# A change to a kernel

A Trainium2 kernel in raw Bass. Each change is traced through the code before it is run; then its result is given, and at the end why.

## The inputs

From the reference program:

~~~python
kernel_name = 'mk_vit_tower_postln_d4_tok_img1024_r4_0de6cd'
~~~

The reference program's inputs, by name, type and shape:

~~~text
x: float32 [32, 3, 96, 96]
L0_tok_W: float32 [256, 768]
L0_tok_b: float32 [256]
L0_tok_cls_token: float32 [1, 1, 256]
L0_tok_pos_embedding: float32 [1, 37, 256]
L0_attn_Wq: float32 [256, 256]
L0_attn_Wk: float32 [256, 256]
L0_attn_Wv: float32 [256, 256]
L0_attn_Wout: float32 [256, 256]
L0_attn_bout: float32 [256]
L0_ffn_Wr: float32 [256, 8]
L0_ffn_Wg: float32 [8, 256, 512]
L0_ffn_Wu: float32 [8, 256, 512]
L0_ffn_Wd: float32 [8, 512, 256]
L1_attn_splat_positions: float32 [64, 256]
L1_attn_splat_log_scales: float32 [64]
L1_attn_splat_amplitudes: float32 [64]
L1_attn_Wv: float32 [256, 256]
L1_attn_Wo: float32 [256, 256]
L1_ffn_w_gate: float32 [16, 256]
L1_ffn_w1_e: float32 [16, 128, 256]
L1_ffn_w3_e: float32 [16, 128, 256]
L1_ffn_w2_e: float32 [16, 256, 128]
L1_ffn_w1_s: float32 [256, 256]
L1_ffn_w3_s: float32 [256, 256]
L1_ffn_w2_s: float32 [256, 256]
L2_attn_Wq: float32 [256, 256]
L2_attn_Wk: float32 [256, 256]
L2_attn_Wv: float32 [256, 256]
L2_attn_Wf1: float32 [256, 32]
L2_attn_Wf2: float32 [32, 512]
L2_attn_Wg1: float32 [256, 32]
L2_attn_Wg2: float32 [32, 256]
L2_attn_Wo: float32 [256, 256]
L2_attn_norm_w: float32 [256]
L2_ffn_w_gate: int32 [768, 256]
L2_ffn_w_up: int32 [768, 256]
L2_ffn_w_down: int32 [256, 768]
L3_attn_Wqkv_w: float32 [768, 256]
L3_attn_Wqkv_b: float32 [768]
L3_attn_conv_w: float32 [256, 256, 3]
L3_attn_conv_b: float32 [256]
L3_attn_out_w: float32 [256, 256]
L3_attn_out_b: float32 [256]
L3_ffn_r1_w: float32 [128, 262]
L3_ffn_r1_b: float32 [128]
L3_ffn_r2_w: float32 [32, 128]
L3_ffn_w_up: float32 [32, 1024, 256]
L3_ffn_w_down: float32 [32, 256, 512]
L3_ffn_a_up: float32 [16, 256, 256]
L3_ffn_a_down: float32 [16, 256, 128]
~~~

## The kernel

This version passes the check below. Parts that the changes do not touch are left out, as marked.

~~~python
from contextlib import ExitStack
import numpy as np
import concourse.bass as bass
from concourse import mybir
F32 = mybir.dt.float32
I32 = mybir.dt.int32
U32 = mybir.dt.uint32
ALU = mybir.AluOpType
ACT = mybir.ActivationFunctionType
AX = mybir.AxisListType.X
P = 128
B = 32
T = 37
SP = 64
D = 256
KD = D // P
NG = 4
GI = B // NG
GN = GI * T
NT = B * T
# ... lines 21 to 31 left out
NJ = sum(b * n for _, b, n, _ in BLOCKS) + T % 2
NR = sum(max(0, min(b, T - c)) for _, b, _, _ in BLOCKS for c in range(b, T, 2 * b)) + T
# ... lines 34 to 36 left out
def build_constants():
    parts = {}
# ... lines 39 to 58 left out
    parts["right"] = np.stack([valid & (t >= c) & (t <= t_) for lv, t_, c in rights], 1)
    parts["pick_right"] = np.stack([valid & (t == t_) for lv, t_, c in rights], 1)
    parts["head_mean"] = (r[:, None] // 32 == r[None, :] // 32) / 32.0
    parts["pair_mask"] = mask
    parts["head_rows"] = r[:, None] // HD == np.arange(8)[None, :]
    parts["pair_rows"] = r[:, None] // SP == np.arange(2 * HD)[None, :] // HD
    parts["not_before"] = -1.0 * (r[:, None] >= r[None, :])
    parts["slot_base"] = np.broadcast_to(SP * np.arange(32), (P, 32))
# ... lines 67 to 72 stand in the diff
    out = []
    for name, a in parts.items():
        a = np.asarray(a, np.float32)
        CONST[name] = (at, a.shape[1])
        at += a.shape[1]
        out.append(a)
    return np.ascontiguousarray(np.concatenate(out, 1))
CONSTS = build_constants()
def bcast(ap, at, n):
    dims = list(ap.ap)
    return bass.AP(ap.tensor, ap.offset, dims[:at + 1] + [[0, n]] + dims[at + 1:])
def tower(nc, inp, out, scratch):
    ctx = ExitStack()
    with ctx:
        def sb(name, shape, dt=F32):
            return ctx.enter_context(nc.sbuf_tensor(name, shape, dt))
        def sem(name):
            return ctx.enter_context(nc.semaphore(name))
        hP = sb("hP", [P, KD, B, SP])
        acc = sb("acc", [P, KD, NT])
        xc = sb("xc", [P, KD, NT])
# ... lines 94 to 99 left out
        spare = sb("spare", [P, SPARE])
# ... lines 101 to 103 left out
        def const(name):
            at, n = CONST[name]
            return cst[:, at:at + n]
# ... lines 107 to 114 left out
        def hgroup(k, g):
            return hP[:, k, g * GI:(g + 1) * GI, 0:T]
# ... lines 117 to 120 left out
        def compact(ap):
            return ap.rearrange("q (a t) -> q a t", t=T)
# ... lines 123 to 137 left out
        def dve_then(ins):
            steps["dve"] += 1
            ins.then_inc(dve_step, 1)
            nc.vector.wait_ge(dve_step, steps["dve"])
# ... lines 142 to 150 left out
        def ln_pe(layer):
            pe = nc.tensor
            if layer % 2:
                pe.wait_ge(ffn_acc, FFN_END[layer])
            else:
                pe.wait_ge(res_ready, RES_END[layer])
# ... lines 157 to 161 left out
            for g in range(NG):
                pe.wait_ge(sq_ready, NG * LN_AT[layer] + g + 1)
# ... lines 164 to 167 left out
        def ln_dve(layer):
            v = nc.vector
            for g in range(NG):
                n = NG * LN_AT[layer] + g + 1
                sl = slice(g * GN, (g + 1) * GN)
                v.wait_ge(mean_ready, n)
                v.tensor_tensor(xc[:, :, sl], acc[:, :, sl], bcast(PS[:, g, 0:GN], 0, KD),
                                ALU.subtract).then_inc(xc_ready, 1)
            for g in range(NG):
                n = NG * LN_AT[layer] + g + 1
                sl = slice(g * GN, (g + 1) * GN)
# ... lines 179 to 185 stand in the diff
                ins.then_inc(h_ready, 1)
        def ln_act(layer):
            a = nc.scalar
            for g in range(NG):
                n = NG * LN_AT[layer] + g + 1
                sl = slice(g * GN, (g + 1) * GN)
                a.wait_ge(xc_ready, n)
                a.activation(acc[:, :, sl], xc[:, :, sl], ACT.Square).then_inc(sq_ready, 1)
# ... lines 194 to 199 left out
            for g in range(NG):
                sl = slice(g * GN, (g + 1) * GN)
                a.activation(rs[:, sl], rs[:, sl], ACT.Exp, scale=-0.5).then_inc(rstd_ready, 1)
        def per(ap, n):
            return bass.AP(ap.tensor, ap.offset, list(ap.ap) + [[0, n]])
        def start_sync():
            nc.sync.dma_start(cst[:, :], inp["consts"]).then_inc(cst_loaded, 16)
# ... lines 207 to 239 left out
        def tok_dve():
# ... lines 241 to 246 left out
            for g in range(NG):
                v.wait_ge(tok_ready, g + 1)
                for c in range(KD):
                    hg = hP[:, c, g * GI:(g + 1) * GI, :]
                    v.tensor_copy(hg[:, :, 0:1], bcast(tok_pos[:, c, 0:1], 0, GI))
                    ins = v.tensor_tensor(hg[:, :, 1:T], PS[:, 2 * g + c, 0:GT].rearrange("q (a t) -> q a t", a=GI),
# ... lines 253 to 265 left out
        def project_dve(bias):
            v = nc.vector
            for g in range(NG):
                proj_count["n"] += 1
                v.wait_ge(proj_ready, proj_count["n"])
                for c in range(KD):
                    ins = v.scalar_tensor_tensor(out=compact(acc[:, c, g * GN:(g + 1) * GN]),
# ... lines 273 to 275 left out
        HN = 4 * T
# ... lines 277 to 291 left out
        shifted = sem("shifted")
# ... lines 293 to 318 left out
        CHUNK, CHUNK_BANK, CHUNK_PREV, CHUNK_READ = {}, {}, {}, {}
# ... lines 320 to 474 left out
        def attention_act(m, bias):
# ... lines 476 to 479 left out
            def evacuate_turned(n):
# ... lines 481 to 483 left out
                src = PS[:, 4:6, :].rearrange("q b (m i t) -> q (b m) i t", m=4, i=2)
                a.activation(pt_s, src[:, :, :, 0:T], ACT.Copy).then_inc(pt_ready, 1)
            def evacuate_heads(kind, j):
                key = (m, kind, j)
                a.wait_ge(chunk_ready, CHUNK[key] + 1)
                src = PS[:, CHUNK_BANK[key], 0:2 * HN].rearrange("q (c i t) -> q c i t", c=2, i=4)
                if kind == "k":
                    if j >= 2:
                        await_keys(a, m, j - 2)
                    dst, scale, b = kt_s[:, j % 2].rearrange("q i c t -> q c i t"), 1.0, 2
                else:
                    dst = q_s[:, :, j * HN:(j + 1) * HN].rearrange("q c (i t) -> q c i t", i=4)
                    scale, b = 0.25, 0 if kind == "q" else 4
                if bias is None:
                    a.activation(dst, src, ACT.Identity, bias=zcol[:, 0:1], scale=scale).then_inc(heads_read, 1)
                else:
                    a.activation(dst[:, 0], src[:, 0], ACT.Identity, bias=bias[:, b:b + 1], scale=scale)
                    a.activation(dst[:, 1], src[:, 1], ACT.Identity, bias=bias[:, b + 1:b + 2],
                                 scale=scale).then_inc(heads_read, 1)
# ... lines 503 to 535 left out
        def attention_dve(m, vbias, obias):
            v = nc.vector
            def shift(n):
                src = PS[:, 2 * (n % 2):2 * (n % 2) + 2, 0:8 * T].rearrange("q b (h j) -> q b h j", h=8)
# ... lines 540 to 563 left out
            def evacuate_values(j):
# ... lines 565 to 567 left out
                for e in range(2):
                    rws = slice(e * SP, (e + 1) * SP)
                    mine = vbias[rws].rearrange("q (m e d) -> q e m d", m=8, e=2)[:, e]
                    ins = v.tensor_tensor(vbd[rws, j % 4, :, :, e * HD:(e + 1) * HD],
# ... lines 572 to 574 left out
            def residual(j):
                v.wait_ge(chunk_ready, CHUNK[m, "o", j] + 1)
                for c in range(KD):
                    ins = v.scalar_tensor_tensor(out=acc[:, c, j * HN:(j + 1) * HN].rearrange("q (i t) -> q i t", i=4),
# ... lines 579 to 666 left out
        def ffn_pe(n, weights_ready):
# ... lines 668 to 671 left out
            def body(i, first):
                base = FFN_STEP[n] + i * S
                ogs = FFN_OG[n] + i * 2 * NG
                def out_product(x, step, ogs):
                    s, g, u = order[x]
                    pe.wait_ge(ffn_hid, step + 1)
                    if u == 0 and not (isinstance(ogs, int) and ogs + s * NG + g < 2):
                        pe.wait_ge(ffn_out, ogs + s * NG + g - 1)
                    for c in range(KD):
                        at = u * UNIT + 4 * P + c * P
                        mm = pe.matmul(PS[:, 4 + 2 * (g % 2) + c, 0:GN], ring[:, s, at:at + P], hact[:, x % 2, :],
                                       start=(u == 0), stop=(u == U - 1))
                    mm.then_inc(ffn_down, 1)
                for x, (s, g, u) in enumerate(order):
                    step = base + x
                    if g == 0 and u == 0:
                        weights_ready(pe)
                    if not (isinstance(step, int) and step < 2):
                        pe.wait_ge(ffn_hid, step - 1)
                    for b in range(2):
                        for k in range(KD):
                            at = u * UNIT + (2 * b + k) * P
                            mm = pe.matmul(PS[:, 2 * (x % 2) + b, 0:GN], ring[:, s, at:at + P], hgroup(k, g),
                                           start=(k == 0), stop=(k == KD - 1))
                    mm.then_inc(ffn_up, 1)
                    if x:
                        out_product(x - 1, step - 1, ogs)
                    elif not first:
                        out_product(S - 1, step - 1, ogs - 2 * NG)
                body.last = lambda: out_product(S - 1, FFN_STEP[n] + FFN[n][0] // 2 * S - 1,
                                                FFN_END[n] - 2 * NG)
            ffn_loop(pe, n, body)
            body.last()
        def ffn_act(n):
            a = nc.scalar
            order = ffn_order(n)
            def body(i, first):
                for x in range(len(order)):
                    step = FFN_STEP[n] + i * len(order) + x
                    a.wait_ge(ffn_up, step + 1)
                    if not (isinstance(step, int) and step < 2):
                        a.wait_ge(ffn_hid, step - 1)
                    a.activation(sg[:, x % 2, :], PS[:, 2 * (x % 2), 0:GN], ACT.Silu).then_inc(ffn_sg, 1)
# ... lines 715 to 720 left out
        def ffn_dve(n):
# ... lines 722 to 726 left out
            def body(i, first):
                def hidden(x):
                    step = FFN_STEP[n] + i * S + x
                    v.wait_ge(ffn_sg, step + 1)
                    if not (isinstance(step, int) and step < 2):
                        v.wait_ge(ffn_down, step - 1)
                    v.tensor_tensor(hact[:, x % 2, :], sg[:, x % 2, :], PS[:, 2 * (x % 2) + 1, 0:GN],
                                    ALU.mult).then_inc(ffn_hid, 1)
                def add_output(s, g, i, peeled):
                    og = FFN_OG[n] + i * 2 * NG + s * NG + g
                    sl = slice(g * GN, (g + 1) * GN)
                    v.wait_ge(ffn_down, FFN_STEP[n] + i * S + (s * NG + g + 1) * U)
                    if not (isinstance(og, int) and og < 2):
                        v.wait_ge(ffn_acc, og - 1)
                    src = PS[:, 4 + 2 * (g % 2):6 + 2 * (g % 2), 0:GN]
                    if s:
                        v.wait_ge(ffn_acc, og - 3)
                    v.tensor_tensor(tmp[:, g % 2], src, acc[:, :, sl], ALU.add).then_inc(ffn_out, 1)
                    v.wait_ge(ffn_out, og + 1)
                    v.tensor_copy(acc[:, :, sl], tmp[:, g % 2]).then_inc(ffn_acc, 1)
                for x, (s, g, u) in enumerate(order):
                    hidden(x)
                    if u == 0:
                        if x:
                            add_output(*order[x - 1][:2], i, first)
                        elif not first:
                            add_output(1, NG - 1, i - 1, False)
                body.last = lambda: add_output(1, NG - 1, E // 2 - 1, False)
# ... lines 755 to 786 left out
        TILES = [(i, min(P, NT - i * P)) for i in range((NT + P - 1) // P)]
        NTL = len(TILES)
        HALVES = (TILES[0:NTL // 2], TILES[NTL // 2:])
        NBLK = 2 * NT // P + 8
        router_dve, router_pe, router_act = sem("router_dve"), sem("router_pe"), sem("router_act")
        ROUTE = {name: n + 1 for names in (
            ("psum_zeroed", "shifted", "marked", "experts", "indices", "spread0", "scale0", "spread1", "scale1"),
            ("logits", "prefixes", "turned_back"), ("exponentials", "root0", "out0", "root1", "out1"))
            for n, name in enumerate(names)}
        ROUTE_END = {"dve": 9, "pe": 3, "act": 5}
        (r_x_ready, r_x_evac, xe_ready, ex_up, ex_sg_ready, ex_hid, ex_down, ex_out) = [sem("r_" + x) for x in (
            "x_ready", "x_evac", "turned_rows", "expert_up", "expert_gate", "expert_hidden", "expert_down", "expert_evac")]
        ex_x_ready, ex_turned, ex_turned_evac = sem("r_expert_x"), sem("r_expert_turned"), sem("r_expert_turn_evac")
        ex_full = [sem("r_expert_loaded%d" % x) for x in range(4)]
# ... lines 801 to 808 stand in the diff
        W1 = D + 4
        X1 = b1(NTL * W1).rearrange("q (i n) -> q i n", i=NTL)
        x1 = X1[:, :, 0:D]
        at1 = b1(2 * NTL).bitcast(U32).rearrange("q (k i) -> q k i", k=2)
# ... lines 813 to 835 left out
        def block1_sync():
            sp = nc.sync
            sp.dma_start(gate_w[:, :], inp["gates"]).then_inc(gate_loaded, 16)
            splat_loads()
            sp.wait_ge(router_dve, ROUTE["experts"])
            def weights(b):
# ... lines 842 to 844 left out
                src = inp["ffn0"][bass.ds(e, 1)].rearrange("a q n -> q (a n)")
                sp.dma_start(w1s[b % 4], src).then_inc(ex_full[b % 4], 16)
# ... lines 847 to 849 left out
            for x, (lo, hi) in enumerate(XG):
                src = inp["paired"][lo * P:hi * P, :].rearrange("(b q) d -> q b d", q=P)
# ... lines 852 to 856 left out
        def load_outputs(y, blocks):
            sp = nc.sync
            for p in range(2):
                sp.wait_ge(ye_scattered[p], 16 * blocks // 2)
            for h, tiles in enumerate(HALVES):
                full = [i for i, n in tiles if n == P]
                for k in range(2):
                    rws = inp["outputs"][k * NT + full[0] * P:k * NT + (full[-1] + 1) * P, :]
                    sp.dma_start(y[k][:, full[0]:full[-1] + 1, :],
                                 rws.rearrange("(i q) d -> q i d", q=P)).then_inc(y_loaded[h], 16)
                    for i, n in tiles:
                        if n < P:
                            rws = inp["outputs"][k * NT + i * P:k * NT + i * P + n, :]
                            sp.dma_start(y[k][0:n, i, :], rws).then_inc(y_loaded[h], 16)
        def outputs_loaded(h, layer):
            return y_loaded[h], (layer + 1) * 16 * 2 * (1 + sum(n < P for i, n in HALVES[h]))
        def scatter_outputs_pool(blocks, n0, to, ye):
            po = nc.gpsimd
            for b in range(blocks):
                po.wait_ge(ex_out, n0 + b + 1)
                po.indirect_dma_start(inp["outputs"], bass.IndirectOffsetOnAxis(ap=to[:, b:b + 1], axis=0),
                                      ye[:, b % 2, :], None, bounds_check=2 * NT - 1,
                                      oob_is_err=False).then_inc(ye_scattered[b % 2], 16)
        def address_outputs_dve(tail, mine, to, to_i):
            v = nc.vector
            dve_then(v.tensor_tensor(to[:, 0], tail[:, :, 1], mine, ALU.not_equal))
            dve_then(v.scalar_tensor_tensor(out=to[:, 1], in0=to[:, 0], scalar=float(NT), in1=tail[:, :, 0], op0=ALU.mult,
                                            op1=ALU.add))
            dve_then(v.tensor_scalar(to_i, to[:, 1], UNUSED, None, ALU.add))
# ... lines 886 to 958 left out
        def block1_act():
            a = nc.scalar
            for i, n in TILES:
                a.wait_ge(r_x_ready, i + 1)
                a.activation(x1[0:n, i, :], PS[0:n, i % 7, 0:D], ACT.Identity, bias=zcol[0:n, 0:1],
                             scale=0.5).then_inc(r_x_evac, 1)
# ... lines 965 to 980 left out
        def block1_pool():
# ... lines 982 to 984 left out
            for i, n in TILES:
                for k in range(2):
                    po.indirect_dma_start(inp["paired"], bass.IndirectOffsetOnAxis(ap=at1[0:n, k, i:i + 1], axis=0),
                                          X1[0:n, i, :], None, bounds_check=NBLK * P - 1,
                                          oob_is_err=False).then_inc(rows_scattered, 16)
            scatter_outputs_pool(NBLK, 0, to1_i, ye1)
        def scale_rows_act(h, tiles, X, c, route):
# ... lines 992 to 997 left out
            for i, n in tiles:
                ins = a.activation(X[:, i, :], X[:, i, :], ACT.Identity, bias=shift[:, i - lo:i - lo + 1],
                                   scale=spread[:, i - lo:i - lo + 1])
# ... lines 1001 to 1019 left out
        def normalize_rows(h, tiles, X, bn, c, gathered, at, weights, ready):
            v = nc.vector
            v.wait_ge(*gathered)
            lo, m = tiles[0][0], len(tiles)
            for k in range(2):
                for i, n in tiles:
                    ins = v.scalar_tensor_tensor(out=X[:, i, :], in0=at[k][:, i, :], scalar=weights[:, k, i:i + 1],
                                                 in1=X[:, i, :], op0=ALU.mult, op1=ALU.add)
                dve_then(ins)
            for i, n in tiles:
                ins = v.bn_stats(bn[:, i, :], X[:, i, :])
            dve_then(ins)
            even, odd = [bn[:, lo:lo + m, 3 * x:3 * x + 3] for x in range(2)]
            apart, mean, spread = [c[:, 3 * h + x, 0:m] for x in range(3)]
            v.tensor_tensor(apart, even[:, :, 1], odd[:, :, 1], ALU.subtract)
            v.tensor_tensor(mean, even[:, :, 1], odd[:, :, 1], ALU.add)
            dve_then(v.tensor_tensor(spread, even[:, :, 2], odd[:, :, 2], ALU.add))
            v.tensor_scalar(mean, mean, 0.5, None, ALU.mult)
            dve_then(v.tensor_tensor(apart, apart, apart, ALU.mult))
            v.scalar_tensor_tensor(out=spread, in0=apart, scalar=D / 4.0, in1=spread, op0=ALU.mult,
                                   op1=ALU.add).then_inc(router_dve, 1)
            v.wait_ge(router_act, ready)
            for i, n in tiles:
                ins = v.tensor_scalar(X[:, i, :], X[:, i, :], mean[:, i - lo:i - lo + 1],
                                      spread[:, i - lo:i - lo + 1], ALU.subtract, ALU.mult)
            ins.then_inc(router_dve, 1)
# ... lines 1046 to 1091 left out
            v.tensor_copy(X1[:, :, D], const("token_no"))
# ... lines 1093 to 1203 left out
        def block2_pe():
# ... lines 1205 to 1246 left out
            def outputs(p):
# ... lines 1248 to 1270 left out
        def block2_act():
# ... lines 1272 to 1298 left out
            def outputs(p):
# ... lines 1300 to 1302 left out
                a.activation(sp_on[:, p % 2, :], PS[:, 6 + p % 2, 0:D], ACT.Identity, bias=zcol[:, 0:1],
                             scale=sp_rec[:, p:p + 1]).then_inc(sp_out_ready, 1)
# ... lines 1305 to 1311 left out
        def block2_dve():
# ... lines 1313 to 1340 left out
            def residual(p):
                v.wait_ge(sp_turned, p + 1)
                src = PS[:, p % 4, 0:2 * P].rearrange("q (k i t) -> q k i t", k=KD, i=2)[:, :, :, 0:T]
# ... lines 1344 to 1355 left out
        NBA = NBLK + NB3
# ... lines 1357 to 1395 left out
        def block3_sync():
# ... lines 1397 to 1400 left out
            def weights(b):
# ... lines 1402 to 1404 left out
                src = inp["ffn1"][bass.ds(e, 1)].rearrange("a q n -> q (a n)")
# ... lines 1406 to 1409 left out
            for x, (lo, hi) in enumerate(XG3):
                src = inp["grouped"][lo * P:hi * P, :].rearrange("(b q) d -> q b d", q=P)
# ... lines 1412 to 1511 left out
        def block3_act():
# ... lines 1513 to 1530 left out
            def first(b):
                a.wait_ge(ex_down, NBLK + b + 1)
                a.wait_ge(ye_scattered[b % 2], 16 * ((NBLK + b) // 2))
                a.activation(ye3[:, b % 2, :], PS[:, 4, 0:D], ACT.Identity, bias=zcol[:, 0:1],
                             scale=ws3[:, b, 0:1]).then_inc(ex_first, 1)
# ... lines 1536 to 1546 left out
        def block3_pool():
# ... lines 1548 to 1550 left out
            for i, n in TILES:
                for k in range(2):
                    po.indirect_dma_start(inp["grouped"], bass.IndirectOffsetOnAxis(ap=at3[0:n, k, i:i + 1], axis=0),
                                          X3[0:n, i, :], None, bounds_check=NB3 * P - 1,
                                          oob_is_err=False).then_inc(rows_scattered, 16)
            scatter_outputs_pool(NB3, NBLK, to3_i, ye3)
        def block3_dve():
# ... lines 1558 to 1613 left out
            v.tensor_copy(X3[:, :, D + 16], const("token_no"))
# ... lines 1615 to 1653 left out
            def add_experts(b):
                v.wait_ge(ex_first, b + 1)
                for u in range(1, O3):
                    ins = v.scalar_tensor_tensor(out=ye3[:, b % 2, :], in0=PS[:, 4 + u // 2, u % 2 * D:(u % 2 + 1) * D],
# ... lines 1658 to 1714 left out
        def pool_then(ins):
            steps["pool"] += 1
            ins.then_inc(pool_step, 1)
            nc.gpsimd.wait_ge(pool_step, steps["pool"])
# ... lines 1719 to 1746 left out
        def block4_pe():
# ... lines 1748 to 1881 left out
            def outputs(q):
# ... lines 1883 to 1928 left out
        def block4_act():
# ... lines 1930 to 1999 left out
            def outputs(q):
# ... lines 2001 to 2039 left out
        def block4_pool():
# ... lines 2041 to 2076 left out
            def add_levels(dst, src, then):
                pool_then(po.tensor_copy(dst[:, :, 0:T], src[:, :, NR - T:NR]))
                at = 0
                for _, b, _, full in BLOCKS:
                    if full:
                        out_ = blocks(dst, b, full, 2 * b, b)
                        ins = po.tensor_tensor(out_, out_, src[:, :, at:at + full * b].rearrange(
# ... lines 2084 to 2103 left out
            def outputs(q):
# ... lines 2105 to 2131 left out
        def block4_dve():
# ... lines 2133 to 2169 left out
            def pairs(q):
                if q:
                    v.wait_ge(gs_o2, q)
                for i in range(2):
                    v.wait_ge(gs_b, 2 * q + i + 1)
                    src = PS[0:NJ, 4 * i:4 * i + 2, 0:4 * NR].rearrange("q b (h t) -> q b h t", h=4)
                    v.tensor_tensor(gs_B[0:NJ, i], src, bcast(bcast(const("pair_mask")[0:NJ, :], 0, 4), 0, 2),
                                    ALU.mult).then_inc(gs_bm, 1)
            def masked(n, i):
                v.wait_ge(gs_at, 4 * n + 4)
                v.wait_ge(gs_slots, 2 * n)
                src = PS[0:NJ, 4:8, 2 * i * NR:2 * (i + 1) * NR].rearrange("q b (c t) -> q b c t", c=2)
# ... lines 2182 to 2217 left out
            for g in range(NG):
                v.wait_ge(gs_rstd, g + 1)
                sl = slice(g * GN, (g + 1) * GN)
                for c in range(KD):
                    ins = v.scalar_tensor_tensor(out=agroup(c, g), in0=agroup(c, g), scalar=gs_nw[:, c:c + 1],
# ... lines 2223 to 2258 left out
        def block6_sync():
            nc.sync.wait_ge(h_ready, NG * 6)
            nc.sync.dma_start(wA[:, 0:w6.at - D], inp["attn3"]).then_inc(wA_loaded, 16)
            nc.sync.dma_start(a6_vb, inp["v_bias"].broadcast_to([P, D])).then_inc(wA_loaded, 16)
# ... lines 2263 to 2288 left out
        NPAIR = E7 // 2
# ... lines 2290 to 2294 left out
        r2 = w7(E7)
        r1b = w7(1)
        r7_end = w7.at
        r1m, r1z, r1s = [w7(P) for _ in range(3)]
# ... lines 2299 to 2305 stand in the diff
        def overlay():
            c = carve(arena, AR)
            c(front)
            return c
        o1 = overlay()
        statT = o1(NT)
        scoreT, wk0, wk1 = [o1(NT) for _ in range(3)]
        small = [o1(NTL * E7).rearrange("q (i e) -> q i e", i=NTL) for _ in range(12)]
        m8_7 = o1(NTL * 8).rearrange("q (i e) -> q i e", i=NTL)
        bn7 = o1(NTL * 6).rearrange("q (i e) -> q i e", i=NTL)
        stat = o1(NTL * 5).rearrange("q (i e) -> q i e", i=NTL)
        c7 = o1(6 * NTL).rearrange("q (x i) -> q x i", x=6)
        m8T, dg7, room7 = o1(8), o1(E7), o1(E7)
        marks, sums7, reset7 = [o1(2 * E7 * NTL).rearrange("q (j e i) -> q j e i", j=2, e=E7) for _ in range(3)]
# ... lines 2320 to 2326 stand in the diff
        ye = o2(2 * D).rearrange("q (s n) -> q s n", s=2)
        ex_w3 = o2(RING)
        ad_w2 = o2(2 * UNIT).rearrange("q (s n) -> q s n", s=2)
        assert o1.at <= o2.at - RING - 2 * UNIT
# ... lines 2331 to 2337 stand in the diff
        r_h1p, r_h1, xe_act, xe_dve = [sem("r_" + x) for x in (
            "hidden_ready", "gelu_ready", "turned_rows_act", "turned_rows_dve")]
        ex_down_full = [sem("r_expert_down_loaded%d" % x) for x in range(4)]
        ad = carve(spare, SPARE)
        ad_w = ad(2 * UNIT).rearrange("q (s n) -> q s n", s=2)
        ad_sg, ad_h = [ad(2 * P).rearrange("q (s n) -> q s n", s=2) for _ in range(2)]
        ad_up = sem("adapter_up")
        ad_gate = sem("adapter_gate")
        ad_hid = sem("adapter_hidden")
        DEEP = 4
# ... lines 2348 to 2355 left out
        def ex_loop(eng, body):
            body(0)
            with eng.Fori(1, NPAIR // DEEP) as i:
                body(i)
        def late(J, n):
            return not isinstance(J, int) or J >= n
        def block7_sync():
            sp = nc.sync
            sp.wait_ge(h_ready, NG * 6)
            sp.dma_start(wA[:, r7_at:r7_end], inp["router"]).then_inc(gate_loaded, 16)
            for dst, row in ((r1m, 0), (r1z, 5)):
                sp.dma_start(dst, inp["router_stats"][row:row + 1, :].broadcast_to([P, P])).then_inc(gate_loaded, 16)
            sp.dma_start(r1s[0:5, :], inp["router_stats"][0:5, :]).then_inc(gate_loaded, 16)
            def pair_up(K):
                if K >= DEEP:
                    sp.wait_ge(ex_up, NBA + K - DEEP + 1)
                for b in range(2):
                    src = inp["experts"][2 * K + b]
                    sp.dma_start(ex_wu[(2 * K + b) % 8], src[:, 0:UPW]).then_inc(ex_full[K % DEEP], 16)
            def pair_down(K):
                if K >= DEEP:
                    sp.wait_ge(ex_down, NBA + 2 * (K - DEEP) + 2)
                sp.dma_start(ad_ws[K % DEEP], inp["ffn3"][K]).then_inc(ex_down_full[K % DEEP], 16)
# ... lines 2379 to 2387 stand in the diff
            sp.wait_ge(res_ready, RES_END[6])
            pair_up(1)
            pair_down(1)
            sp.wait_ge(router_pe, ROUTER["logits"])
            for K in (2, 3):
                pair_up(K)
                pair_down(K)
            sp.wait_ge(rows_scattered, 3 * 16 * 2 * NTL)
            src = inp["rows"].rearrange("(j q) d -> q j d", q=P)
            for x in range(4):
                sp.dma_start(xg[:, 4 * x:4 * x + 4], src[:, 4 * x:4 * x + 4]).then_inc(xg_loaded[x], 16)
# ... lines 2399 to 2409 stand in the diff
                rws = out_rows[full[0] * P:(full[-1] + 1) * P, :].rearrange("(i q) d -> q i d", q=P)
                sp.dma_start(rws, X[:, full[0]:full[-1] + 1]).then_inc(all_stored, 16)
                for i, n in tiles:
                    if n < P:
                        sp.dma_start(out_rows[i * P:i * P + n, :], X[0:n, i, :]).then_inc(all_stored, 16)
            sp.wait_ge(all_stored, 16 * 3)
        def flat(banks, n):
            return [(b, min(512, n - 512 * j)) for j, b in enumerate(banks)]
# ... lines 2418 to 2424 stand in the diff
                for k in range(KD):
                    mm = pe.transpose(PS[0:n, i % 8, k * P:(k + 1) * P], xc[:, k, i * P:i * P + n], ident)
                mm.then_inc(r_x_ready, 1)
            pe.wait_ge(r_x_evac, 2 * NTL + NTL)
            pe.wait_ge(router_dve, ROUTER["zeros_marked"])
            pe.wait_ge(gate_loaded, 16 + 64)
            for g in range(NG):
                sl = slice(g * GN, (g + 1) * GN)
# ... lines 2433 to 2436 left out
            pe.wait_ge(router_dve, ROUTER["stats"])
# ... lines 2438 to 2440 left out
            pe.wait_ge(router_dve, ROUTER["stats_copied"])
            for g in range(NG):
                sl = slice(g * GN, (g + 1) * GN)
                pe.matmul(PS[:, 4 + g, 0:GN], r1s[0:5, :], statT[0:5, sl], start=False, stop=True).then_inc(r_h1p, 1)
            pe.wait_ge(r_h1, NG)
            pe.wait_ge(router_dve, ROUTER["psum_zeroed"])
# ... lines 2447 to 2449 left out
            pe.wait_ge(router_dve, ROUTER["scores"])
# ... lines 2451 to 2453 left out
            pe.wait_ge(router_dve, ROUTER["threshold"])
            pe.matmul(PS[:, 4, 0:E7], const("ones")[0:E7, :], dg7[0:E7], start=True, stop=True).then_inc(router_pe, 1)
            pe.wait_ge(router_dve, ROUTER["marked"])
# ... lines 2457 to 2461 left out
            pe.matmul(PS[:, 7, 0:E7], const("ones"), sums7[:, 0, :, NTL - 1], start=True, stop=True).then_inc(router_pe, 1)
# ... lines 2463 to 2518 left out
            def body(i):
                for z in range(DEEP):
                    J = DEEP * i + z
                    prior = (z + DEEP - 1) % DEEP
                    pe.wait_ge(ex_x_ready, NBA + J + 1)
                    if late(J, 2):
                        pe.wait_ge(ex_hid, NBA + J - 1)
                    up(z, 0, J, i)
                    if late(J, 1):
                        turn_hidden(prior % 2, J - 1)
                    up(z, 1, J, i)
                    adapter_up(z, J, i)
                    if late(J, 1):
                        down(prior, J - 1)
# ... lines 2533 to 2535 left out
        def block7_act():
# ... lines 2537 to 2540 left out
                    a.wait_ge(router_dve, ROUTER["last_tile_zeroed"])
# ... lines 2542 to 2544 left out
            a.activation(c7[:, 2:4, :], c7[:, 2:4, :], ACT.Sqrt).then_inc(router_act, 1)
            for g in range(NG):
                a.wait_ge(r_h1p, g + 1)
                a.activation(h1[:, g * GN:(g + 1) * GN], PS[:, 4 + g, 0:GN], ACT.Gelu, bias=r1b).then_inc(r_h1, 1)
            a.wait_ge(router_dve, ROUTER["shifted"])
            a.activation(small[0], small[0], ACT.Exp).then_inc(router_act, 1)
            for x in range(0, NPAIR // 2, 2):
                a.wait_ge(xe_ready, NBA + x + 1)
                a.activation(xe[:, x * 512:(x + 1) * 512], PS[:, x, :], ACT.Copy).then_inc(xe_act, 1)
            def evacuate_turned(y, J):
                a.wait_ge(ex_turned, J + 1)
                if not isinstance(J, int) or J >= 1:
                    a.wait_ge(ex_down, NBA + 2 * J)
                a.activation(ex_hT[:, y, :], PS[:, 4 + y, :], ACT.Copy).then_inc(ex_turned_evac, 1)
            def body(i):
                for z in range(DEEP):
                    J, y = DEEP * i + z, z % 2
                    if late(J, 1):
                        evacuate_turned(1 - y, J - 1)
                    a.wait_ge(ex_up, NBA + J + 1)
                    if late(J, 2):
                        a.wait_ge(ex_hid, NBA + J - 1)
                    a.activation(ex_sg[:, y, :], PS[:, 2 * y, :], ACT.Silu).then_inc(ex_sg_ready, 1)
                    a.wait_ge(ad_up, J + 1)
                    if late(J, 2):
                        a.wait_ge(ad_hid, J - 1)
                    a.activation(ad_sg[:, y, :], PS[:, 6 + y, 256:256 + P], ACT.Silu).then_inc(ad_gate, 1)
            ex_loop(a, body)
            evacuate_turned(1, NPAIR - 1)
            for h in range(2):
                cols = c7[:, 3 * h + 2, 0:len(HALVES[h])]
                a.wait_ge(router_dve, ROUTER["spread%d" % h])
                act_then(a.activation(cols, cols, ACT.Ln, scale=1.0 / D, bias=epscol[:, 0:1]))
                a.activation(cols, cols, ACT.Exp, scale=-0.5).then_inc(router_act, 1)
        def block7_pool():
            po = nc.gpsimd
            po.wait_ge(router_dve, ROUTER["indices"])
# ... lines 2582 to 2621 stand in the diff
            for i, n in TILES:
                v.wait_ge(r_x_evac, 2 * NTL + i + 1)
                ins = v.bn_stats(bn7[:, i, :], X[:, i, :])
            dve_then(ins)
            even, odd = [bn7[:, :, 3 * x:3 * x + 3] for x in range(2)]
            v.tensor_tensor(c7[:, 0, :], even[:, :, 1], odd[:, :, 1], ALU.subtract)
            v.tensor_tensor(c7[:, 1, :], even[:, :, 1], odd[:, :, 1], ALU.add)
# ... lines 2629 to 2636 left out
            v.tensor_scalar(c7[:, 2, :], c7[:, 2, :], 1.0 / (D - 1), None, ALU.mult).then_inc(router_dve, 1)
            v.tensor_reduce(stat[:, :, 2], X, AX, ALU.min)
            v.tensor_reduce(stat[:, :, 3], X, AX, ALU.max)
            v.wait_ge(router_act, ROUTER["roots"])
            v.tensor_copy(stat[:, :, 1], c7[:, 2, :])
            v.tensor_copy(stat[:, :, 4], c7[:, 3, :]).then_inc(router_dve, 1)
            v.memset(reset7, 1.0)
            v.wait_ge(router_pe, ROUTER["stats_turned"])
# ... lines 2645 to 2647 left out
            v.wait_ge(router_dve, ROUTER["stats_copied"])
            v.memset(PS[:, 0, :], 0.0).then_inc(router_dve, 1)
            dve_then(v.memset(reset7[:, :, :, 0:1], 0.0))
            v.wait_ge(router_pe, ROUTER["logits"])
            lg = PS[:, 0, 0:NTL * E7].rearrange("q (i e) -> q i e", i=NTL)
            pr, score, weight, sel, gt, eq, pre, rst, t8, kept, slot, rank = small
            dve_then(v.tensor_reduce(c7[:, 0, :], lg, AX, ALU.max))
            v.tensor_tensor(pr, lg, per(c7[:, 0, :], E7), ALU.subtract).then_inc(router_dve, 1)
            v.wait_ge(router_act, ROUTER["exponentials"])
# ... lines 2657 to 2681 left out
            v.wait_ge(router_pe, ROUTER["threshold_spread"])
# ... lines 2683 to 2688 left out
            v.wait_ge(router_pe, ROUTER["prefixes"])
# ... lines 2690 to 2695 left out
            v.tensor_tensor(slot, slot, bcast(const("slot_base"), 0, NTL), ALU.add)
            dve_then(v.tensor_tensor(turned(kept), turned(eq), marks[:, 0], ALU.add))
            flat2 = lambda x: x.rearrange("q i e -> q (i e)")
            dve_then(v.tensor_tensor_scan(flat2(rank), flat2(rst), flat2(kept), 0.0, ALU.mult, ALU.add))
            v.tensor_reduce(c7[:, 0, :], kept, AX, ALU.add)
            dve_then(v.tensor_tensor(rank, rank, kept, ALU.mult))
            for k in range(2):
                v.scalar_tensor_tensor(out=gt, in0=rank, scalar=k + 1.0, in1=slot, op0=ALU.is_equal, op1=ALU.mult)
                dve_then(v.scalar_tensor_tensor(out=t8, in0=rank, scalar=k + 1.0, in1=weight, op0=ALU.is_equal,
                                                op1=ALU.mult))
# ... lines 2706 to 2722 stand in the diff
                    J, y = DEEP * i + z, z % 2
                    v.wait_ge(ex_sg_ready, NBA + J + 1)
                    if late(J, 2):
                        v.wait_ge(ex_turned, J - 1)
                    v.tensor_tensor(ex_h[:, y, :], ex_sg[:, y, :], PS[:, 2 * y + 1, :], ALU.mult).then_inc(ex_hid, 1)
                    v.wait_ge(ad_gate, J + 1)
                    if late(J, 2):
                        v.wait_ge(ex_down, NBA + 2 * J - 2)
                    v.scalar_tensor_tensor(out=ad_h[:, y, :], in0=ad_sg[:, y, :], scalar=0.05,
                                           in1=PS[:, 6 + y, 256 + P:256 + 2 * P], op0=ALU.mult,
                                           op1=ALU.mult).then_inc(ad_hid, 1)
                    if late(J, 1):
                        evacuate(1 - y, J - 1)
# ... lines 2736 to 2742 stand in the diff
            tok_sync()
            block0_loads()
            block1_sync()
            block3_sync()
# ... lines 2747 to 2795 left out
def rows(w):
# ... lines 2797 to 2807 left out
def lay_out(i):
# ... lines 2809 to 2845 left out
    return {k: np.ascontiguousarray(v) for k, v in a.items()}
def kernel(**inputs):
    import concourse.bacc as bacc
    from concourse.bass_utils import run_bass_kernel_spmd
    arrays = {f"in_{k}": v for k, v in lay_out({k: np.asarray(v) for k, v in inputs.items()}).items()}
    nc = bacc.Bacc("TRN2", target_bir_lowering=False, num_devices=1)
    inp = {k[3:]: nc.dram_tensor(k, v.shape, mybir.dt.from_np(v.dtype), kind="ExternalInput").ap()
# ... lines 2853 to 2859 stand in the diff
    tower(nc, inp, out, scratch)
    r = run_bass_kernel_spmd(nc, [arrays], core_ids=[0])
    return r.results[0]["out"]
~~~

## The check

Each version is built for the chip and then run in the instruction-level simulator with its race detector on. The run must end, and the outputs must be finite and agree with the reference within bounds. A version can fail by a data race, a semaphore race, a deadlock, NaN or inf, wrong values, a read of memory that it has not written, or a refusal by the build. The simulator fills memory that was never written with NaN and refuses most reads of bytes that still belong to an earlier tile.

## Change 1, to the kernel above

~~~diff
--- before.py
+++ after.py
@@ -67,6 +67,7 @@
     parts["block_edge"] = np.broadcast_to(P * np.arange(10), (P, 10))
     parts["block_no"] = np.broadcast_to(np.arange(2 * B * T // P + 8), (P, 2 * B * T // P + 8))
     parts["token_no"] = P * np.arange(10)[None, :] + r[:, None] - UNUSED
+    parts["pair_slot"] = SP * (2 * np.arange(16)[None, :] + r[:, None] // SP)
     parts["tail"] = np.stack([r < B * T % P, -3.0 * (r >= B * T % P)], 1)
     parts["tril4"] = np.broadcast_to((np.arange(4)[None, :] < np.arange(4)[:, None]).reshape(1, 16), (P, 16))
     at = 0
@@ -179,7 +180,7 @@
                 v.wait_ge(xc_ready, n)
                 v.wait_ge(rstd_ready, n)
                 for k in range(KD):
-                    if layer in (0, 2):
+                    if layer in (0, 2, 6):
                         ins = v.tensor_tensor(xc[:, k, sl], xc[:, k, sl], rs[:, sl], ALU.mult)
                     else:
                         ins = v.tensor_tensor(hgroup(k, g), compact(xc[:, k, sl]), compact(rs[:, sl]), ALU.mult)
@@ -801,8 +802,6 @@
         xg_loaded = [sem("r_rows_loaded%d" % x) for x in range(4)]
         XG = ((0, 2), (2, 10), (10, 18), (18, NBLK))
         rows_scattered = sem("r_rows_scattered")
-        ye_stored = [sem("ye_stored%d" % y) for y in range(2)]
-        y_gathered = [sem("y_gathered%d" % x) for x in range(2)]
         ye_scattered = [sem("ye_scattered%d" % y) for y in range(2)]
         y_loaded = [sem("y_loaded%d" % x) for x in range(2)]
         b1 = carve(arena, AR)
@@ -2299,7 +2298,9 @@
         UPW = 2048
         ex_up7 = w7(UPW)
         r7 = carve(arena, AR)
-        X = r7(NTL * D).rearrange("q (i n) -> q i n", i=NTL)
+        W7 = D + 2
+        XW = r7(NTL * W7).rearrange("q (i n) -> q i n", i=NTL)
+        X = XW[:, :, 0:D]
         rows_at = r7(2 * NTL).bitcast(U32).rearrange("q (k i) -> q k i", k=2)
         rows_w = r7(2 * NTL).rearrange("q (k i) -> q k i", k=2)
         front = r7.at
@@ -2320,7 +2321,9 @@
         h1 = rs
         nz = aT[:, :, :, :].rearrange("q k a t -> q (k a t)")[:, 0:KD * NT].rearrange("q (k n) -> q k n", k=KD)
         o2 = overlay()
-        xg = o2(NPAIR * D).rearrange("q (j n) -> q j n", j=NPAIR)
+        xg = o2(NPAIR * W7).rearrange("q (j n) -> q j n", j=NPAIR)
+        to7 = o2(2 * NPAIR).rearrange("q (x b) -> q x b", x=2)
+        to7_i = o2(NPAIR).bitcast(U32)
         xe = o2(NPAIR * D)
         ex_x = o2(2 * 2 * P).rearrange("q (s k n) -> q s k n", s=2, k=2)
         ex_sg, ex_h, ex_hT = [o2(2 * 512).rearrange("q (s n) -> q s n", s=2) for _ in range(3)]
@@ -2331,7 +2334,7 @@
         y_rows = [xg.rearrange("q j n -> q (j n)")[:, 0:NTL * D].rearrange("q (i n) -> q i n", i=NTL),
                   spare[:, 2 * UNIT + 4 * P:2 * UNIT + 4 * P + NTL * D].rearrange("q (i n) -> q i n", i=NTL)]
         ROUTER = {name: n + 1 + ROUTE_END[eng] for eng, names in (
-            ("dve", ("compact", "last_tile_zeroed", "zeros_marked", "spreads", "stats", "stats_copied", "psum_zeroed", "shifted",
+            ("dve", ("last_tile_zeroed", "zeros_marked", "spreads", "stats", "stats_copied", "psum_zeroed", "shifted",
              "scores", "threshold", "marked", "indices", "spread0", "out0", "spread1", "out1")),
             ("pe", ("stats_turned", "logits", "scores_turned", "threshold_spread", "prefixes")),
             ("act", ("roots", "exponentials", "scale0", "scale1"))) for n, name in enumerate(names)}
@@ -2379,9 +2382,6 @@
                 for b in range(2):
                     src = inp["experts"][2 * K + b]
                     sp.dma_start(ex_wd[(2 * K + b) % 8], src[:, UPW:RING]).then_inc(ex_down_full[K % DEEP], 16)
-            def store_rows(J):
-                sp.wait_ge(ex_out, NBA + J + 1)
-                sp.dma_start(inp["yrows"][J * P:(J + 1) * P, :], ye[:, J % 2, :]).then_inc(ye_stored[J % 2], 16)
             sp.wait_ge(ffn_down, FFN_STEPS)
             pair_up(0)
             pair_down(0)
@@ -2399,11 +2399,9 @@
             for J in range(NPAIR):
                 if J + DEEP < NPAIR:
                     pair_up(J + DEEP)
-                if J:
-                    if J - 1 + DEEP < NPAIR:
-                        pair_down(J - 1 + DEEP)
-                    store_rows(J - 1)
-            store_rows(NPAIR - 1)
+                if J and J - 1 + DEEP < NPAIR:
+                    pair_down(J - 1 + DEEP)
+            load_outputs(y_rows, NBA + NPAIR)
             for h, tiles in enumerate(HALVES):
                 sp.wait_ge(router_dve, ROUTER["out%d" % h])
                 full = [i for i, n in tiles if n == P]
@@ -2418,7 +2416,6 @@
         def block7_pe():
             pe = nc.tensor
             block_before(pe, 7)
-            pe.wait_ge(router_dve, ROUTER["compact"])
             for i, n in TILES:
                 if i >= 8:
                     pe.wait_ge(r_x_evac, 2 * NTL + i - 7)
@@ -2582,40 +2579,30 @@
             for i, n in TILES:
                 for k in range(2):
                     po.indirect_dma_start(inp["rows"], bass.IndirectOffsetOnAxis(ap=rows_at[0:n, k, i:i + 1], axis=0),
-                                          X[0:n, i, :], None, bounds_check=NPAIR * P - 1,
+                                          XW[0:n, i, :], None, bounds_check=NPAIR * P - 1,
                                           oob_is_err=False).then_inc(rows_scattered, 16)
             po.wait_ge(xe_act, NPAIR // 4)
             po.wait_ge(xe_dve, NPAIR // 4)
-            def body(i):
-                for z in range(DEEP):
-                    J, y = DEEP * i + z, z % 2
-                    if late(J, 2):
-                        po.wait_ge(ad_up, J - 1)
-                    src = xe[:, bass.ds(po.snap(J * D) if not isinstance(J, int) else J * D, D)]
-                    po.tensor_copy(ex_x[:, y].rearrange("q k n -> q (k n)"), src).then_inc(ex_x_ready, 1)
-                if isinstance(i, int):
-                    for k in range(2):
-                        pool_then(po.memset(y_rows[k], 0.0))
-            ex_loop(po, body)
-            for y in range(2):
-                po.wait_ge(ye_stored[y], 16 * NPAIR // 2)
-            for h, tiles in enumerate(HALVES):
-                for i, n in tiles:
-                    for k in range(2):
-                        po.indirect_dma_start(y_rows[k][0:n, i, :], None, inp["yrows"],
-                                              bass.IndirectOffsetOnAxis(ap=rows_at[0:n, k, i:i + 1], axis=0),
-                                              bounds_check=NPAIR * P - 1, oob_is_err=False).then_inc(y_gathered[h], 16)
+            def scatter_rows(J):
+                po.wait_ge(ex_out, NBA + J + 1)
+                po.indirect_dma_start(inp["outputs"], bass.IndirectOffsetOnAxis(ap=to7_i[:, J:J + 1], axis=0),
+                                      ye[:, J % 2, :], None, bounds_check=2 * NT - 1,
+                                      oob_is_err=False).then_inc(ye_scattered[J % 2], 16)
+            for J in range(NPAIR):
+                if J >= 2:
+                    po.wait_ge(ad_up, J - 1)
+                po.tensor_copy(ex_x[:, J % 2].rearrange("q k n -> q (k n)"),
+                               xe[:, J * D:(J + 1) * D]).then_inc(ex_x_ready, 1)
+                if J >= 2:
+                    scatter_rows(J - 2)
+            for J in range(NPAIR - 2, NPAIR):
+                scatter_rows(J)
         def block7_dve():
             v = nc.vector
             block_before(v, 7)
-            for k in range(KD):
-                for g in range(NG):
-                    ins = v.tensor_copy(compact(xc[:, k, g * GN:(g + 1) * GN]), hgroup(k, g))
-            ins.then_inc(router_dve, 1)
             v.memset(X[:, NTL - 1, :], 0.0).then_inc(router_dve, 1)
             v.wait_ge(gate_loaded, 16 + 64)
             v.tensor_scalar(r1z, r1z, 1.0 / D, None, ALU.mult)
-            v.wait_ge(router_dve, ROUTER["compact"])
             dve_then(v.tensor_scalar(nz, xc[:, :, :], -1e-6, None, ALU.is_gt))
             v.scalar_tensor_tensor(out=nz, in0=xc[:, :, :], scalar=1e-6, in1=nz, op0=ALU.is_lt,
                                    op1=ALU.mult).then_inc(router_dve, 1)
@@ -2706,17 +2693,23 @@
                 v.tensor_reduce(c7[:, 1 + k, :], gt, AX, ALU.add)
                 v.tensor_reduce(rows_w[:, k, :], t8, AX, ALU.add)
                 dve_then(v.tensor_scalar(c7[:, 3 + k, :], c7[:, 0, :], k + 1.0, 2.0 * NPAIR * P, ALU.is_lt, ALU.mult))
-                ins = v.tensor_tensor(rows_at[:, k, :], c7[:, 1 + k, :], c7[:, 3 + k, :], ALU.add)
-            ins.then_inc(router_dve, 1)
+                v.tensor_tensor(rows_at[:, k, :], c7[:, 1 + k, :], c7[:, 3 + k, :], ALU.add)
+            dve_then(v.scalar_tensor_tensor(out=t8, in0=rank, scalar=1.0, in1=bcast(const("slot_base"), 0, NTL),
+                                            op0=ALU.is_equal, op1=ALU.mult))
+            v.tensor_copy(XW[:, :, D], const("token_no"))
+            v.tensor_reduce(XW[:, :, D + 1], t8, AX, ALU.add).then_inc(router_dve, 1)
             for x in range(1, NPAIR // 2, 2):
                 v.wait_ge(xe_ready, NBA + x + 1)
                 v.tensor_copy(xe[:, x * 512:(x + 1) * 512], PS[:, x, :]).then_inc(xe_dve, 1)
+            for x in range(4):
+                v.wait_ge(xg_loaded[x], 48)
+            address_outputs_dve(xg[:, :, D:D + 2], const("pair_slot"), to7, to7_i)
             def evacuate(y, J):
                 v.wait_ge(ex_down, NBA + 2 * J + 2)
                 if not isinstance(J, int):
-                    v.wait_ge(ye_stored[y], (J - y) * 8)
+                    v.wait_ge(ye_scattered[y], 8 * NBA + (J - y) * 8)
                 elif J >= 2:
-                    v.wait_ge(ye_stored[y], 16 * (J // 2))
+                    v.wait_ge(ye_scattered[y], 8 * NBA + 16 * (J // 2))
                 v.tensor_copy(ye[:, y, :], PS[:, 6 + y, 0:D]).then_inc(ex_out, 1)
             def body(i):
                 for z in range(DEEP):
@@ -2736,7 +2729,7 @@
             ex_loop(v, body)
             evacuate(1, NPAIR - 1)
             for h, tiles in enumerate(HALVES):
-                normalize_rows(h, tiles, X, bn7, c7, (y_gathered[h], 16 * 2 * len(tiles)), y_rows, rows_w, ROUTER["scale%d" % h])
+                normalize_rows(h, tiles, X, bn7, c7, outputs_loaded(h, 2), y_rows, rows_w, ROUTER["scale%d" % h])
         @block.sync
         def _(sp):
             start_sync()
@@ -2853,7 +2846,7 @@
            for k, v in arrays.items()}
     out = nc.dram_tensor("out", (B, T, D), F32, kind="ExternalOutput").ap()
     scratch = nc.dram_tensor("scratch", (3, 32, NT), F32, kind="Internal").ap()
-    for name, n, width in (("rows", (2 * NT // P + 8) * P, D), ("yrows", 16 * P, D),
+    for name, n, width in (("rows", 16 * P, D + 2),
                            ("paired", (2 * NT // P + 8) * P, D + 4), ("grouped", (2 * NT + 4 * (P - 1)) // P * P, D + 20),
                            ("outputs", 2 * NT, D)):
         inp[name] = nc.dram_tensor(name, (n, width), F32, kind="Internal").ap()
~~~

### Trace

1. The diff, in order.
 - Constant `pair_slot` [P,16] is added.
 - LN layer 6 writes `xc` in place instead of `hP`.
 - `ye_stored` and `y_gathered` are dropped.
 - `X` becomes the first 256 columns of `XW`, which is 258 wide.
 - `xg` becomes 258 wide, and `to7` and `to7_i` are new.
 - `compact` leaves the DVE names of `ROUTER`.
 - The SP queue loses `store_rows` and gains `load_outputs`.
 - PE loses its wait on `compact`.
 - Pool scatters `XW`, is unrolled, loses two memsets, and scatters `ye` to `outputs` through `to7_i`.
 - DVE loses the compact copy, fills `XW` columns 256 and 257, and builds addresses.
 - `evacuate` and `normalize_rows` wait on other semaphores.
 - DRAM `rows` becomes 2048 x 258, and `yrows` goes.

2. LN 6. Does DVE read `xc` before its own writes land? The old block copied `hgroup(k, g)` right after `block_before(v, 7)`. Those bytes also came from this engine's LN 6, on the same `h_ready` increments. The new first reader, `tensor_scalar(nz, xc...)`, sits behind the same `block_before`, so the ordering needed is the same one, though its body is left out. ACT's read of `xc` for Square precedes `rstd_ready`, which DVE awaits before the in-place multiply. PE and the router read only `xc` in the printed lines, and its values equal the old copy.

3. PE without `compact`. Its transposes write banks 0 to 7. DVE reads the LN mean banks before `xc_ready`, and the Ln inputs are consumed before `rstd_ready`; both come before `h_ready`. The body of `block_before` is left out. Layers 0 and 2 feed blocks 1 and 3 in this same `xc` form.

4. `ROUTER` numbers. One name and one increment (`ins.then_inc(router_dve, 1)` after the copies) disappear together. The order then is memset (last_tile_zeroed), nz (zeros_marked) and so on. `indices` still has one increment, now on the last `tensor_reduce`. `rows_at` for k=1 is followed by a `dve_then`, and the token copy precedes the reduce on the FIFO Vector queue. The count agrees.

5. Tail values. `XW[:, :, D]` receives token - UNUSED. `t8` = slot_base where rank is 1, and summing over experts gives the first expert's 64e. Its previous readers are behind the `dve_then` in the k loop, and its write is awaited before the reduce. Row 64e+pos lies in tile e//2, partition half e%2. `pair_slot` gives 64*(2J + r//64), so tile 5 partition 70 gives 704 = 64*11, the right expert. Equality gives k=0, and anything else adds NT=1184. The same rank decides `rows_w[:, k]`, so slot and weight agree.

6. Empty slots. A zero row would give 0 or 1184, plus UNUSED. Blocks 1 and 3 use this same convention to be out of bounds. The lines that clear `rows` are left out. Old reads of all 16 tiles depended on the same initialisation, but the width now differs; no printed line settles a hard-coded width.

7. Tokens with fewer than two kept experts. Their row in `outputs` is not rewritten by block 7, and the zeroing of `y_rows` is gone. Does NaN come in? `outputs` has 2*NT = 2368 rows, and blocks 1 and 3 scatter both choices of every token there. The remaining content is finite and old, and `t8` sums to weight 0 for that k. Zero times finite is zero, so the value stands.

8. Pad rows. NT = 9*128+32, so tile 9 loads partitions 0:32 only, while `normalize_rows` reads all 128. For `y_rows[0]` partitions 32:128 hold words 2304:2560 of `xg`, written by the gathers. For `y_rows[1]` they are `spare` words 4352:4608 (UNIT 768, 2*768+512+2304). The removed memset used to cover them. Earlier writers of these words are in left-out blocks. Stale finite data would be harmless, because only `X[0:n, i, :]` is stored. This place stays open as a risk.

9. Semaphore totals. NBLK = 18+8 = 26. `grouped` has (2368+508)//128 = 22 tiles, so NBA = 48. Before block 7 each `ye_scattered` holds 24*16 = 384 = 8*NBA. J=2 awaits 384+16, reached by scatter 0. J=7 (y=1) awaits 384+48, and scatters 1, 3 and 5 give that. J=15 awaits 384+112, seven scatters. `load_outputs` awaits 16*64//2 = 512 = 384+128. Each parity has one scatter in flight, since the next `ye` write awaits the previous one.

10. `y_loaded`. Half 0 gets 32 per call, and three calls give 96 = 3*16*2*1. Half 1 gets 64 per call, giving 192 = 3*16*2*2. `xg_loaded` at 48 is the third 16, so it is the full count.

11. Deadlock? Pool at J=2 issues x2, then awaits ex_out for block 0. PE at step 1 needs only x1 and runs down(0). DVE at step 1 runs `evacuate(0, 0)`. At J=9 the scatter of 7 needs PE and DVE step 8, with x8 and x9 issued. The tail scatters 14 and 15, which need PE's last down and DVE's final `evacuate`. SP's `pair_up(J+4)` awaits ex_up of J, and `pair_down(J+3)` awaits down of J-1; neither depends on later SP work. No cycle forms. DVE's new wait on `xg_loaded` needs only `rows_scattered`.

12. Races. `to7_i` is written and awaited before the first `ex_out`, so Pool sees it. Loading over `xg` follows all scatters, hence the DVE tail read and the PE turns. `outputs` reads by block 3 reach DVE through `y_loaded`, then Pool through `indices`. The normalizing writes to `X` follow SP's wait on `rows_scattered`. The DMA page of the Trainium skill makes the full completion count the proof of landing, and these waits use full counts.

13. Space and operands. `XW` adds 20 words, `xg` 32, `to7` and `to7_i` 48: 100 words, or 400 bytes per partition, with `cst` 64 more. The arena total cannot be formed. The Pool operands are all SBUF or DRAM.

14. Weighing. Counts, addresses and ordering close. The riskiest new access is the scatter of `ye` through `to7_i`, closed by `po.wait_ge(ex_out, NBA + J + 1)` and the `ye_scattered` waits in `evacuate`. What is left is the pad of `y_rows[1]` and the unseen clearing of `rows`; neither shows a fault in the printed lines. A pass is forecast.

Verdict before the run: it passes the check (chance of passing: 77 in 100).

### Result

The version read memory that it had not written, or went out of bounds.

~~~text
RuntimeError: Attempt to read data for sbuf tensor spare (id: 15) accessed memory that's partially uninitialized
~~~

## Trying a fix

Step 8 found it: the message's `spare` holds `y_rows[1]`, whose tile 9 pad, words 4352:4608 of partitions 32:128, lost its memset. A repair can write that tile before `load_outputs`; Pool's old place after its fourth `ex_x` copy keeps the former ordering.

~~~diff
--- before.py
+++ after.py
@@ -2596,4 +2596,6 @@
                 if J >= 2:
                     scatter_rows(J - 2)
+                if J == 3:
+                    pool_then(po.memset(y_rows[1][:, NTL - 1, :], 0.0))
             for J in range(NPAIR - 2, NPAIR):
                 scatter_rows(J)
~~~

The memset writes all 128 partitions of the tile that `normalize_rows` reads. `pool_then` awaits it before the later scatters, whose `ye_scattered` counts precede SP's load, so the load's 32 rows land afterwards. Earlier users of `spare` had to be finished at this place before too. `y_rows[0]` needs nothing, since the `xg` gathers write it. The unseen clearing of the wider `rows`, and values that the first fault hid, remain the risk; a pass is more likely. Chance of passing: 84 in 100.

The patched version passed the check.

The pass confirms the cure: the bytes are written, in an order that the race detector accepts, and the change stays whole. It leaves the stored results on a chip, where the patched version was not run, untested. The forecast's "the `xg` gathers write it" is false: SP's plain loads from `inp["rows"]` write those words. Pool gains one wait on its own memset, now also behind `scatter_rows(1)`. After SP's load the memset's zeros remain only in pad partitions whose results are never stored, so it serves the check's rule on written bytes and leaves the kernel's output as it was.

## Why change 1 failed

The deciding rule, for most reads every byte read must have been written, comes from the check. Before the change `pool_then(po.memset(y_rows[k], 0.0))` kept it for both buffers. On a chip (not run) the stored results would not change: the Vector page of the Trainium skill gives each partition its own lane, the activations are per partition too, and only `X[0:n, i, :]` of the short tile is stored.

The trace in hindsight. Step 8 reached the place, then excused it with "Stale finite data would be harmless, because only `X[0:n, i, :]` is stored". Its sentence "Earlier writers of these words are in left-out blocks" named writers that it could not quote, and the run shows that they did not cover all of these bytes. The step also answered a question about output values where the check asks whether the bytes were written. The printed lines name a writer of partitions 32 to 127 for `y_rows[0]` and none for `y_rows[1]` once the memset goes; `ad_w`, `ad_sg` and `ad_h` end at 2·UNIT + 4·P, exactly where `y_rows[1]` begins.

Step 14 then said "neither shows a fault in the printed lines", although the diff itself removes the only printed write of those bytes. Step 8 also credits the `xg` words to "the gathers"; they are written by SP's plain loads.

The other open point, clearing of the widened `rows`, is not touched by the repair, and the patched version passes, so the run gives no sign of a fault there.

To carry over. When a change removes a memset of a buffer that a later load fills only in part, compare the partitions of the last, short tile's load with those its readers take, and name a remaining writer for every byte of each partition that is read but not loaded. Harmless pad values do not satisfy a checker of unwritten reads.
